# A change to a kernel

A Trainium2 kernel in Tile. Each change is traced through the code before it is run; then its result is given, and at the end why.

## The inputs

From the reference program:

~~~python
kernel_name = 'mk_seq_preln_d1_jaxref_r4_6d8ef3'
~~~

The reference program's inputs, by name, type and shape:

~~~text
L0_attn_x: float32 [8, 512, 512]
L0_attn_Wq: float32 [512, 512]
L0_attn_Wk: float32 [128, 512]
L0_attn_Wv: float32 [128, 512]
L0_attn_memory: float32 [128, 128]
L0_attn_memory_norm: float32 [128, 1]
L0_attn_memory_weight: float32 [1]
L0_ffn_router_w: float32 [16, 512]
L0_ffn_e_bias: float32 [16]
L0_ffn_gate_up_proj: float32 [16, 384, 512]
L0_ffn_down_proj: float32 [16, 512, 192]
L0_ffn_shared_gate_w: float32 [192, 512]
L0_ffn_shared_up_w: float32 [192, 512]
L0_ffn_shared_down_w: float32 [512, 192]
~~~

## The kernel

This version passes the check below. Parts that the changes do not touch are left out, as marked.

~~~python
from collections import deque
from contextlib import ExitStack, nullcontext
import concourse.bass as bass
import concourse.tile as tile
from concourse import mybir
from concourse.bass import ds
from concourse._compat import with_exitstack
F32 = mybir.dt.float32
F16 = mybir.dt.float16
BF16 = mybir.dt.bfloat16
I32 = mybir.dt.int32
U32 = mybir.dt.uint32
U16 = mybir.dt.uint16
# ... lines 14 to 16 left out
PSUM = bass.MemoryType.PSUM
DRAM = bass.MemoryType.DRAM
D = 512
S = 512
E = 16
I = 192
WS = 64.0
IWS = 1.0 / WS
SPAN = 64.0
XW = 1024 + 4 * E
SGW = 2 * I + E
GRP = 8
# ... lines 29 to 40 stand in the diff
C_J = C_ESEG + 16
C_LI = C_J + 16
C_SH = C_LI + 16
C_UT = C_SH + 16
C_P = C_UT + 128
C_TOT = C_P + 1
P_BLK = 0
# ... lines 48 to 53 left out
def geometry(nb):
    ntok = nb * S
# ... lines 56 to 59 left out
def body(ctx, tc, x, wqkv, memn, mw, rw, ebias, wgu, wdn, sgu, sdn, cst, pst, tio, out, dbg=None, nb=8):
    nc = tc.nc
    NTOK, SEG, NT = geometry(nb)
    NROW = E * SEG + 128
    con = ctx.enter_context(tc.tile_pool(name="con", bufs=1))
    dr = ctx.enter_context(tc.tile_pool(name="dr", bufs=1, space=DRAM))
# ... lines 66 to 69 left out
    half = con.tile([128, 2], F32, name="half")
    nc.vector.memset(half, 0.5)
    cmx = con.tile([128, 1], F32, name="cmx")
    nc.vector.memset(cmx, 0.0)
    xp_d = dr.tile([NTOK, D], F32, name="xp_d")
    q_d = dr.tile([nb, 4, 512, 512], F16, name="q_d")
    k_d = dr.tile([nb, 512, 512], F16, name="k_d")
    v_d = dr.tile([nb, 128, 4, 2, 128], F32, name="v_d")
    xs_d = dr.tile([NROW, XW], U16, name="xs_d")
# ... lines 79 to 89 stand in the diff
    def layernorm_stats(pool, src, n, tag):
        st = pool.tile([128, n, 6], F32, name=f"st{tag}")
        mv = pool.tile([128, n, 2], F32, name=f"mv{tag}")
        rs = pool.tile([128, n], F32, name=f"rs{tag}")
        for i in range(n):
            nc.vector.bn_stats(st[:, i, :], src[:, i, :])
            nc.vector.bn_aggr(mv[:, i, :], st[:, i, :])
        nc.gpsimd.tensor_scalar(rs, mv[:, :, 1], 1e-5, None, ALU.add)
        nc.gpsimd.tensor_tensor(rs, rs, mhalf[:, 0:n], ALU.pow)
        return mv, rs
    with ExitStack() as c0:
# ... lines 101 to 115 left out
        def normalize(b, t):
# ... lines 117 to 121 left out
            row = a3.tile([128, 1024], F16, name="row", bufs=4)
            nc.vector.tensor_scalar(mv[:, 0, 0:1], mv[:, 0, 0:1], -1.0, None, ALU.mult)
            nc.gpsimd.tensor_scalar(xn, x4[:, t, :], mv[:, 0, 0:1], rs[:, 0:1], ALU.add, ALU.mult)
# ... lines 125 to 130 left out
        with tc.manual_schedule(engines={EN.SP, EN.Activation, EN.DVE, EN.Pool}):
# ... lines 132 to 146 left out
            def first_norm(t, mv, rs):
                xn = a2.tile([128, 512], F32, name="xn", bufs=3)
                row = a3.tile([128, 1024], F16, name="row", bufs=4)
                nc.vector.tensor_scalar(xn, x4[:, t, :], mv[:, 0, 0:1], rs[:, 0:1], ALU.subtract, ALU.mult)
# ... lines 151 to 156 left out
            for t in range(4):
                first_norm(t, *st.pop(t))
                if t < 2:
                    st[t + 2] = first_stats(t + 2)
            for c in range(4):
                nc.vector.scalar_tensor_tensor(wl[:, c, :], wf[c], WS, wh[:, c, :], ALU.mult, ALU.subtract)
            if nb > 1:
# ... lines 164 to 170 left out
        nc.vector.tensor_scalar(wcol, wcol, 1.0, None, ALU.add)
        nc.vector.reciprocal(wcol, wcol)
        vscale = con.tile([128, 1], F32, name="vscale")
        nc.vector.tensor_scalar(vscale, wcol, -IWS, IWS, ALU.mult, ALU.add)
        nc.vector.tensor_scalar(mm[:, 0:128], mm[:, 0:128], wcol, None, ALU.mult)
# ... lines 176 to 183 left out
        for g in range(4):
            q2 = w0.tile([128, 2, 512], F16, name=f"qlp{g}")
            nc.vector.tensor_scalar(q2[:, 1, :], zero, pc[:, P_COL + 4 + g : P_COL + 5 + g], None, ALU.add)
            qlp.append(q2)
        blk = w0.tile([128, 64], BF16, name="blk")
        nc.vector.tensor_copy(blk, pc[:, P_BQ : P_BQ + 64])
        def project(ps, xT, f0):
            terms = [(wh, c, k) for c in range(4) for k in (c, 4 + c)] + [(wl, c, c) for c in range(4)]
            for n, (w, c, k) in enumerate(terms):
                nc.tensor.matmul(ps, w[:, c, f0 : f0 + 128], xT[:, k, :], start=n == 0, stop=n == 11)
        def memory_part(b, g, sg, more=0):
            x4 = x4s[b]
            me = a2.tile([128, 4, 128], F32, name="me")
            for u in range(2):
# ... lines 198 to 206 left out
                nc.vector.tensor_tensor(
                    me[:, 2 * u : 2 * u + 2, :], am[:, :, 0:128], rd.unsqueeze(2).to_broadcast([128, 2, 128]), ALU.mult
                )
            xc = x4[:, :, g * 128 : (g + 1) * 128]
            nc.gpsimd.tensor_tensor(xc, xc, me, ALU.add)
            if g == 3:
                nc.gpsimd.dma_start(xp_d[b * S : (b + 1) * S, :].rearrange("(t p) d -> p t d", p=128), x4)
        held, after = deque(), deque()
        for b in range(nb):
# ... lines 216 to 223 left out
            nc.vector.tensor_scalar(kb, kb, kb, 1.0 / (S * S), ALU.mult, ALU.mult)
            nc.vector.scalar_tensor_tensor(kl, kp, IWS, kh, ALU.mult, ALU.subtract)
            sqk = a2.tile([128, 512], BF16, name="sqk")
            nc.scalar.activation(sqk, kp, AF.Square, scale=IWS)
            nc.scalar.dma_start(kv[:, 0:4:2, :], kh.unsqueeze(1).to_broadcast([128, 2, 512]))
            nc.sync.dma_start(kv[:, 1, :], kl)
            sqs = []
            for g in range(4):
                qp = pp.tile([128, 512], F32, name="pj")
                project(qp, xT, g * 128)
                if after:
                    after.popleft()()
# ... lines 236 to 238 left out
                nc.vector.scalar_tensor_tensor(ql[:, 0, :], qp, IWS, qh, ALU.mult, ALU.subtract)
                sq = a2.tile([128, 512], BF16, name="sq", bufs=5)
                nc.scalar.activation(sq, qp, AF.Square, scale=IWS)
                sqs.append(sq)
                if g == 0 and b + 2 < nb:
                    late = load_x(b + 2, 4)
                if b + 1 < nb:
                    normalize(b + 1, g)
                qv = q_d[b, g].rearrange("(f t) n -> f t n", t=4)
                nc.scalar.dma_start(qv[:, 0:2, :], qh.unsqueeze(1).to_broadcast([128, 2, 512]))
# ... lines 249 to 255 left out
                nc.vector.scalar_tensor_tensor(ex, ex, 1.0, th, ALU.add, ALU.mult)
                nc.vector.scalar_tensor_tensor(ex, ex, 2.0, th, ALU.add, ALU.mult)
                nc.vector.scalar_tensor_tensor(sg, qp, IWS, ex, ALU.mult, ALU.max)
                held.append((b, g, sg))
                if len(held) > 3:
                    memory_part(*held.popleft())
# ... lines 262 to 284 left out
            def bound(b=b, nx=nx, kb=kb, kv=kv):
# ... lines 286 to 291 left out
                nc.vector.tensor_scalar(qc[:, 0:2], qk[:, 1:3], qc[:, 2:3], None, ALU.mult)
                nc.gpsimd.tensor_tensor(qc[:, 0:2], qc[:, 0:2], half, ALU.pow)
                nc.vector.tensor_tensor(qc[:, 2:3], qc[:, 0:1], qc[:, 1:2], ALU.add)
                nc.vector.tensor_tensor(cmx, cmx, qc[:, 2:3], ALU.max)
                nc.vector.tensor_scalar(
                    qc[:, 3:4], qc[:, 0:1], pc[:, P_COL + 3 : P_COL + 4], pc[:, P_COL + 1 : P_COL + 2], ALU.mult, ALU.add
                )
                kc = kst[b % 2]
                nc.scalar.activation(
                    kc[:].rearrange("p (a n) -> p a n", a=4),
                    ones16.unsqueeze(1).to_broadcast([128, 4, 128]),
                    AF.Copy,
                    scale=qc[:, 3:4],
                )
                nc.sync.dma_start(kv[:, 3, :], kc)
            after.append(bound)
# ... lines 308 to 314 stand in the diff
            fl = con.tile([1, 2], F32, name="fl")
            fli = con.tile([1, 1], I32, name="fli")
            nc.vector.reduce_max(fl[:, 0:1], cp, AX.X)
            nc.vector.tensor_scalar(fl[:, 1:2], fl[:, 0:1], 0.25 * 1.02, SPAN, ALU.mult, ALU.is_le)
            nc.vector.tensor_copy(fli, fl[:, 1:2])
        with tc.issue_after(turned.ins):
            for more in range(1, len(held) + 1):
                memory_part(*held.popleft(), more)
    tight = nc.values_load(fli[0:1, 0:1], min_val=0, max_val=1, skip_runtime_bounds_check_because="it is a comparison")
    with tc.If(tight < 1):
        with ExitStack() as cg:
            gp = cg.enter_context(tc.tile_pool(name="gp", bufs=2))
            gs = cg.enter_context(tc.tile_pool(name="gs", bufs=4, space=PSUM))
            gt = cg.enter_context(tc.tile_pool(name="gt", bufs=2, space=PSUM))
            for b in range(nb):
                kt = gp.tile([128, 4, 512], F16, name="gk")
                nc.sync.dma_start(kt, k_d[b].rearrange("(j p) n -> p j n", p=128))
                for g in range(4):
                    qt = gp.tile([128, 4, 512], F16, name="gq")
                    nc.sync.dma_start(qt, q_d[b, g].rearrange("(j p) n -> p j n", p=128))
                    mt = gt.tile([8, 512], F32, name="mt")
                    for t in range(4):
                        mx = gp.tile([128, 8], F32, name="mx")
                        for h in range(8):
                            j, r = h // 2, 64 * (h % 2)
                            sp = gs.tile([128, 512], F32, name="sp")
                            nc.tensor.matmul(
                                sp, qt[r : r + 64, j, t * 128 : (t + 1) * 128], kt[r : r + 64, j, :], start=True, stop=True
                            )
                            nc.vector.reduce_max(mx[:, h : h + 1], sp, AX.X)
                        nc.tensor.transpose(mt[:, t * 128 : (t + 1) * 128], mx, ident)
                    m2 = gp.tile([8, 2, 512], F16, name="m2")
                    nc.vector.tensor_scalar(m2[:, 0, :], mt, -1.0 / 64.0, None, ALU.mult)
                    nc.vector.scalar_tensor_tensor(m2[:, 1, :], mt, -1.0 / 64.0, m2[:, 0, :], ALU.mult, ALU.subtract)
                    rows = q_d[b, g].rearrange("(h r) n -> h r n", r=64)
                    nc.sync.dma_start(rows[:, 19, :], m2[:, 0, :])
# ... lines 351 to 356 stand in the diff
    wp = ctx.enter_context(tc.tile_pool(name="wp", bufs=1))
    sg_w = wp.tile([128, 4 * 2 * SGW], F16, name="sg_w")
    sd_w = wp.tile([128, 1536], F16, name="sd_w")
    eb = wp.tile([128, 16], F32, name="eb")
    msum = wp.tile([128, 16], F16, name="msum")
    nc.vector.memset(msum, 0.0)
    ids = wp.tile([128, NTOK // 128], I32, name="ids")
# ... lines 364 to 374 left out
    sm = ctx.enter_context(tc.tile_pool(name="sm", bufs=2))
# ... lines 376 to 378 left out
    fill_d = dr.tile([128, XW], U16, name="fill_d")
    def behind(ins):
        return nullcontext() if ins is None else tc.issue_after(ins.ins)
# ... lines 382 to 386 left out
    both = []
    ROWS = "other rows of the sorted buffer"
    OUTS = "other rows of the output"
    def ffn_up(ps, xt, wt, w, reg=None):
        n = 0
        for c in range(4):
            for xk, wo in ((c, 0), (c, 1), (4 + c, 0)):
                o = (2 * c + wo) * w
                rhs = wt[:, o : o + w] if reg is None else wt[:, ds(reg + o, w)]
                m = nc.tensor.matmul(ps, xt[:, xk, :], rhs, start=n == 0, stop=n == 11)
                n += 1
        return m
    def ffn_turn(pst, h):
        pt = pst.tile([128, 256], F32, name="m")
        nc.tensor.transpose(pt[:, 0:128], h[:, 0:128], ident)
        nc.tensor.transpose(pt[:, 128:256], h[:, 128:256], ident)
        hh = sm.tile([128, 256], F16, name="hh")
        hl = sm.tile([128, 256], F16, name="hl")
        nc.scalar.activation(hh, pt, AF.Copy)
        nc.vector.tensor_tensor(hl, pt, hh, ALU.subtract)
        return hh, hl
    def ffn_down(psy, hh, hl, wt, reg=None):
        py = psy.tile([128, 512], F32, name="m")
        for i, (l, o, r) in enumerate(
# ... lines 411 to 417 left out
        ):
            rhs = wt[0:r, o : o + 512] if reg is None else wt[0:r, ds(reg + o, 512)]
            last[PE] = nc.tensor.matmul(py, l, rhs, start=i == 0, stop=i == 4)
        return py
    def glu(ps, table):
        h = sm.tile([128, 256], F32, name="h")
        if table:
            nc.scalar.activation(h[:, 0:192], ps[:, 0:192], AF.Silu, scale=IWS)
            nc.vector.scalar_tensor_tensor(h[:, 0:192], ps[:, 192:384], IWS, h[:, 0:192], ALU.mult, ALU.mult)
        else:
            nc.scalar.activation(h[:, 0:192], ps[:, 0:192], AF.Tanh, scale=0.5 * IWS)
            nc.vector.scalar_tensor_tensor(h[:, 0:192], h[:, 0:192], 1.0, ps[:, 0:192], ALU.add, ALU.mult)
            nc.vector.scalar_tensor_tensor(h[:, 0:192], ps[:, 192:384], 0.5 * IWS * IWS, h[:, 0:192], ALU.mult, ALU.mult)
        nc.vector.tensor_copy(h[:, 192:256], h[:, 128:192])
        return h
    class List:
        def __init__(self, n, final):
            self.n, self.final, self.regs = n, final, {}
        def count(self, psm):
            ct = psm.tile([16, 1], F32, name="m")
            nc.tensor.matmul(ct, msum, ones16[:, 0:1], start=True, stop=True)
            ci = sm.tile([16, 1], I32, name="ci", bufs=1)
            nc.vector.tensor_scalar(ci, ct, 127.0 if self.final else 0.0, None, ALU.add)
            nc.vector.tensor_scalar(ci, ci, 7, None, ALU.arith_shift_right)
            self.av = av = sm.tile([16, 1], F32, name="av", bufs=1)
            nc.vector.tensor_tensor(av, ci, done, ALU.subtract)
            self.av16 = sm.tile([16, 1], F16, name="av16", bufs=1)
            nc.vector.tensor_copy(self.av16, av)
            self.from_ = done
            if self.final:
                self.from_ = sm.tile([16, 1], F32, name="from", bufs=1)
                nc.vector.scalar_tensor_tensor(self.from_, ct, 1.0 / 128.0, av, ALU.mult, ALU.subtract)
        def ends(self, psm):
# ... lines 451 to 457 left out
            cus = sm.tile([16, 3], F32, name="cus", bufs=1)
            nc.vector.tensor_copy(cus[:, 0:w], cu[:, 0:w])
            self.af = sm.tile([16, n], F32, name="af", bufs=1)
            nc.vector.tensor_scalar(self.af, tis[:, 0:n], cus[:, 0:1], None, ALU.is_ge)
            self.bc = sm.tile([16, 2], F32, name="bc", bufs=1)
# ... lines 463 to 465 left out
            nc.vector.tensor_scalar(self.bc[:, 0:1], self.bc[:, 0:1], 128.0, float(SEG), ALU.mult, ALU.add)
            self.cus = cus
            if self.final:
                self.left = sm.tile([1, 1], I32, name="left", bufs=1)
# ... lines 470 to 472 left out
        def rows(self, psm):
# ... lines 474 to 479 left out
            self.ei = sm.tile([1, n], I32, name="eif" if self.final else "ei", bufs=1 if self.final else 5)
            nc.vector.tensor_scalar(self.ei, er[:, 0, :], float(E - 1), None, ALU.min)
            d0 = sm.tile([1, 2], F32, name="d0", bufs=1)
            nc.vector.tensor_scalar(d0[:, 0:1], self.from_[0:1, :], 128.0, 128.0, ALU.mult, ALU.add)
            bf = sm.tile([1, n], F32, name="bf", bufs=1)
            nc.vector.scalar_tensor_tensor(bf, tis[0:1, 0:n], 128.0, er[:, 1, :], ALU.mult, ALU.add)
            self.bi = sm.tile([1, n], I32, name="bif" if self.final else "bi", bufs=1 if self.final else 5)
            nc.vector.tensor_scalar(self.bi, bf, d0[:, 0:1], float(E * SEG), ALU.add, ALU.min)
            if self.final:
                nc.vector.tensor_tensor(d0[:, 1:2], done[0:1, :], self.from_[0:1, :], ALU.subtract)
                nc.vector.tensor_tensor(bf, er[:, 2, :], tis[0:1, 0:n], ALU.subtract)
                of = sm.tile([1, n], F16, name="of", bufs=1)
                nc.vector.tensor_scalar(of, bf, d0[:, 1:2], 128.0, ALU.add, ALU.mult)
# ... lines 493 to 502 left out
        def values(self, what, engine, t, top):
            g = t // GRP
            key = (what, engine, g)
            if key not in self.regs:
                src = self.ei if what == "e" else self.bi
                with behind(last.get(engine)):
                    _, v = nc.values_load_multi_w_load_instructions(
                        src[0:1, g * GRP : min(self.n, g * GRP + GRP)],
                        engines=[engine],
                        min_val=0,
                        max_val=top,
                        skip_runtime_bounds_check_because="the list is clamped to the buffer and to the experts",
                    )
                self.regs[key] = v
            return self.regs[key][t - g * GRP]
    queue = deque()
    pipe = deque([None, None])
    SP, ACT, PE = mybir.EngineType.SP, mybir.EngineType.Activation, mybir.EngineType.PE
    class Page:
        def __init__(self, lst, t, nw, no, pool, keep=None):
            self.pool, self.keep = pool, keep
            self.lst, self.t, self.nw, self.no, self.stage, self.reg = lst, t, nw, no, 0, None
        def load(self, stage):
            if stage >= 1 and self.stage < 1:
                base = self.lst.values("b", SP, self.t, E * SEG)
                ev = self.lst.values("e", SP, self.t, E - 1)
                self.xr = rt.tile([128, 8, 128], F16, name="xr")
                i1 = nc.sync.dma_start_transpose(self.xr.bitcast(U16), xs_d[ds(base, 128), 0:1024])
                self.mt = rt.tile([128, 4], U16, name="mt", bufs=8)
                i2 = nc.sync.dma_start(self.mt, xs_d[ds(base, 128), ds(ev * 4 + 1024, 4)])
                last[SP] = i2
                for i in (i1, i2):
                    free_of(i, row_writes[self.nw :], ROWS)
                    row_reads.append(i)
                self.stage = 1
            if stage >= 2 and self.stage < 2 and self.keep is None:
                ea = self.lst.values("e", ACT, self.t, E - 1)
                self.wt = dwp.tile([128, 1536], F16, name="dw")
                last[ACT] = nc.scalar.dma_start(self.wt, dn_d[ds(ea, 1)].rearrange("o p n -> (o p) n"))
                self.stage = 2
        def up(self, psm, table):
            ep = self.lst.values("e", PE, self.t, E - 1)
            ps = psm.tile([128, 384], F32, name="m")
            last[PE] = ffn_up(ps, self.xr, gu, 384, ep * 3072)
            if self.keep is not None:
                self.wt, self.reg = self.keep, ep * 1536
            self.h = glu(ps, table)
        def store(self, py):
# ... lines 551 to 553 left out
            if self.lst.final:
                on = nc.vector.tensor_scalar(y, py, weight, self.lst.mask[:, self.t : self.t + 1], ALU.mult, ALU.mult)
            else:
                on = nc.vector.tensor_scalar(y, py, weight, None, ALU.mult)
            ids = [self.mt[:, 2:4].bitcast(I32)]
            n = len(out_adds)
            if n > 1:
                two = pool.tile([128, n], I32, name="two")
                with behind(on):
                    for k in range(n):
                        nc.vector.tensor_scalar(two[:, k : k + 1], ids[0], float(n), float(k), ALU.mult, ALU.add)
                ids = [two[:, k : k + 1] for k in range(n)]
            for k, adds in enumerate(out_adds):
                i = nc.gpsimd.indirect_dma_start(
# ... lines 568 to 573 left out
                    compute_op=ALU.add,
                )
                free_of(i, out_writes[self.no :], OUTS)
                for other in out_adds:
                    if other is not adds:
                        free_of(i, other[len(both) :], OUTS)
                adds.append(i)
    def advance(u, psu, pst, psy, table):
        a, b = pipe
        if u is not None:
            u.load(2)
            u.up(psu, table)
        if b is not None:
            b.halves = ffn_turn(pst, b.h)
        if a is not None:
            a.store(ffn_down(psy, *a.halves, a.wt, a.reg))
        for d, nxt in enumerate(list(queue)[0:2]):
            nxt.load(2 - d)
        pipe.popleft()
        pipe.append(u)
    with ExitStack() as c1:
        at = c1.enter_context(tc.tile_pool(name="at", bufs=2))
# ... lines 596 to 598 left out
        ps_v = c1.enter_context(tc.tile_pool(name="ps_v", bufs=1, space=PSUM))
        early = ExitStack()
        ps_x = early.enter_context(tc.tile_pool(name="ps_x", bufs=1, space=PSUM))
        ps_m = early.enter_context(tc.tile_pool(name="ps_e", bufs=1, space=PSUM))
        turns = 0
        wst = c1.enter_context(tc.tile_pool(name="wst", bufs=1))
        wloads, wjobs, wlate = deque(), deque(), deque()
        def stage(parts, n):
            box = []
            def fetch():
# ... lines 609 to 617 left out
                box.append(t)
            wloads.append(fetch)
            return box
        def split(box, o, n, hi, lo, p0=0, then=None):
            def job():
                src = box[0][:, o : o + n]
                nc.gpsimd.tensor_scalar(hi(), src, WS, 0.0, ALU.mult, ALU.add)
                def rest():
                    h = lo() if p0 else hi()
                    with behind(last.get("pv")):
                        nc.vector.scalar_tensor_tensor(lo(), src[p0:128, :], WS, h, ALU.mult, ALU.subtract)
                    if then is not None:
                        then()
                return rest
            wjobs.append((job, o == 0))
# ... lines 633 to 640 left out
        def add_down(src, keep, then):
            w = []
            def tile():
                if not w:
                    w.append(keep if keep is not None else wst.tile([128, 1536], F16, name="w16"))
                return w[0]
# ... lines 647 to 658 left out
        def weights(n):
            while wlate:
                wlate.popleft()()
            for _ in range(n):
                if wjobs:
                    job, first = wjobs.popleft()
                    if first and wloads:
                        wloads.popleft()()
                    wlate.append(job())
        def small_loads():
            nc.sync.dma_start(eb, ebias.partition_broadcast(128))
            nc.sync.dma_start(tis, tio[0:n_tis].partition_broadcast(16))
            fill = at.tile([128, 4, XW], U16, name="rows", bufs=1)[:, 0, :]
            nc.vector.memset(fill, 0)
            nc.vector.tensor_copy(
                fill[:, 1024:XW].bitcast(I32).rearrange("p (e k) -> p e k", k=2)[:, :, 1], fidx.to_broadcast([128, E])
            )
            nc.sync.dma_start(fill_d, fill)
            nc.sync.dma_start(xs_d[E * SEG : E * SEG + 128, :], fill)
            nc.sync.dma_start(out[NTOK : NTOK + 128, :], fill[:, 0:1024].bitcast(F32))
        def fill_before(e):
            with behind(last["ld"]):
                i = nc.sync.dma_start(xs_d[e * SEG : e * SEG + 128, :], fill_d)
# ... lines 682 to 688 stand in the diff
                turns += 1
                if ps_x is not None and turns % 3 == 0:
# ... lines 691 to 704 stand in the diff
                    vt[:, kc, 32 * h : 32 * h + 32],
                    pt[h // 2][:, h % 2, :],
# ... lines 707 to 734 stand in the diff
                xn = tf.tile([128, 512], F32, name="f32t")
                nc.vector.tensor_scalar(xn, xs[:, t % 2, :], mv[:, 0, 0:1], rs[:, 0:1], ALU.subtract, ALU.mult)
                rowf = rows[:, t, 0:1024].bitcast(F16)
                nc.vector.tensor_copy(rowf[:, 0:512], xn)
                nc.vector.tensor_tensor(rowf[:, 512:1024], xn, rowf[:, 0:512], ALU.subtract)
# ... lines 740 to 746 stand in the diff
                def load(self, stage):
                    pass
                def up(self, psm, table):
                    ps = psm.tile([128, SGW], F32, name="m")
                    ffn_up(ps, xts[self.t], sg_w, SGW)
                    self.h = glu(ps, table)
                    nc.scalar.activation(s[:, self.t, :], ps[:, 384:400], AF.Tanh, scale=0.5 * IWS)
                def store(self, py):
                    t = self.t
                    y = tf.tile([128, 512], F32, name="f32t")
                    nc.vector.scalar_tensor_tensor(y, py, IWS, x1[t // 2][:, t % 2, :], ALU.mult, ALU.add)
                    r0 = b * S + t * 128
                    i = nc.sync.dma_start(out[r0 : r0 + 128, :], y)
                    free_of(i, out_adds[0], OUTS)
                    out_writes.append(i)
# ... lines 762 to 808 stand in the diff
            return [Page(lst, t, len(row_writes), no, tf) for t in range(lst.n)]
        def fill(n):
            for _ in range(n):
                if queue:
                    advance(queue.popleft(), ps_m, ps_m, ps_m, False)
        def router(b, rows, s):
            sb = sm.tile([128, 4, 16], F32, name="sb", bufs=1)
            m8 = sm.tile([128, 4, 8], F32, name="m8", bufs=1)
            i8 = sm.tile([128, 4, 8], U32, name="i8", bufs=1)
            oh = sm.tile([128, 4, 4, 16], F32, name="oh", bufs=1)
            mk = sm.tile([128, 4, 16], F16, name="mk", bufs=1)
            def choose(t0=0, t1=4):
                f4 = [128, t1 - t0, 4, 16]
                w = slice(t0, t1)
                nc.vector.tensor_scalar(s[:, w], s[:, w], 0.5, 0.5, ALU.mult, ALU.add)
                nc.vector.tensor_tensor(
                    sb[:, w], s[:, w], eb.unsqueeze(1).to_broadcast([128, t1 - t0, 16]), ALU.add
                )
                for t in range(t0, t1):
                    nc.vector.max(m8[:, t, :], sb[:, t, :])
                    nc.vector.max_index(i8[:, t, :], m8[:, t, :], sb[:, t, :])
                nc.vector.tensor_copy(m8[:, w, 0:4], i8[:, w, 0:4])
                jx = cs[:, C_J : C_J + 16].unsqueeze(1).unsqueeze(1).to_broadcast(f4)
                nc.vector.tensor_tensor(oh[:, w], m8[:, w, 0:4].unsqueeze(3).to_broadcast(f4), jx, ALU.is_equal)
                with nc.allow_low_precision("sums of zeros and a one"):
                    nc.vector.reduce_sum(mk[:, w], oh[:, w].rearrange("p t k e -> p t e k"), AX.X)
            def weigh(t0=0, t1=4):
                n = t1 - t0
                f4 = [128, n, 4, 16]
                w = slice(t0, t1)
                pos = ps_m.tile([128, 4, 16], F32, name="m")[:, 0:n]
                for t in range(t0, t1):
                    nc.tensor.matmul(pos[:, t - t0, :], ones16, msum, start=True, stop=False)
                    for u in range(t0, t):
                        nc.tensor.matmul(pos[:, t - t0, :], ones16, mk[:, u, :], start=False, stop=False)
                    nc.tensor.matmul(pos[:, t - t0, :], ut16, mk[:, t, :], start=False, stop=True)
                nc.vector.tensor_tensor(s[:, w], s[:, w], mk[:, w], ALU.mult)
                ws = sm.tile([128, 4], F32, name="ws")[:, 0:n]
                nc.vector.reduce_sum(ws, s[:, w], AX.X)
                nc.vector.tensor_scalar(ws, ws, 1e-20, None, ALU.add)
                nc.vector.reciprocal(ws, ws)
                nc.vector.tensor_scalar(ws, ws, IWS, None, ALU.mult)
                meta = rows[:, w, 1024:XW].bitcast(F32).rearrange("p t (e k) -> p t e k", k=2)
                nc.vector.tensor_tensor(
                    meta[:, :, :, 0], s[:, w], ws.unsqueeze(2).to_broadcast([128, n, 16]), ALU.mult
                )
                nc.vector.tensor_copy(
                    meta.bitcast(I32)[:, :, :, 1],
                    ids[:, 4 * b + t0 : 4 * b + t1].unsqueeze(2).to_broadcast([128, n, 16]),
                )
                sl = sm.tile([128, 4, 16], F32, name="sl", bufs=1)[:, 0:n]
                eseg = cs[:, C_ESEG : C_ESEG + 16].unsqueeze(1).to_broadcast([128, n, 16])
                nc.vector.tensor_tensor(sl, pos, eseg, ALU.add)
                nc.vector.tensor_tensor(oh[:, w], oh[:, w], sl.unsqueeze(2).to_broadcast(f4), ALU.mult)
                slf = sm.tile([128, 4, 4], F32, name="slf", bufs=1)[:, 0:n]
                nc.vector.reduce_sum(slf, oh[:, w], AX.X)
                sli = sm.tile([128, 4, 4], I32, name="sli", bufs=2)[:, 0:n]
                nc.vector.tensor_copy(sli, slf)
                for t in range(t0, t1):
                    nc.vector.tensor_tensor(msum, msum, mk[:, t, :], ALU.add)
                return [lambda t=t: scatter(sli, t, t - t0) for t in range(t0, t1)]
            def scatter(sli, t, u):
                for k in range(4):
                    i = nc.gpsimd.indirect_dma_start(
                        xs_d,
                        bass.IndirectOffsetOnAxis(ap=sli[:, u, k : k + 1].bitcast(U32), axis=0),
                        rows[:, t, :],
                        None,
                        bounds_check=NROW - 1,
                        oob_is_err=True,
                    )
                    free_of(i, row_writes, ROWS)
# ... lines 881 to 943 stand in the diff
        while rests:
            rests.popleft()()
        while wjobs or wlate:
            weights(1)
        final = List(n_last, True)
        for part in (final.count, final.ends, final.rows):
            part(ps_m)
            fill(1)
    fin = ctx.enter_context(tc.tile_pool(name="fin", bufs=10))
    dn = None
    dloads = deque()
    def last_pages(lst, t0, t1, nw, no):
        with ExitStack() as c2:
# ... lines 957 to 959 left out
            old = len(queue)
            queue.extend(Page(lst, t, nw, no, fin, dn) for t in range(t0, t1))
            while queue:
                advance(queue.popleft(), ps_u, ps_t, ps_y, True)
                old -= 1
                for _ in range(DNL if old > 0 else E):
                    if dloads:
                        e = dloads.popleft()
                        with behind(last[SP]):
                            nc.sync.dma_start(dn[:, e * 1536 : e * 1536 + 1536], dn_d[e])
            for _ in range(2):
                advance(None, ps_u, ps_t, ps_y, True)
    n_main = n_last - SPARE
    last_pages(final, 0, n_main, len(row_writes), 4 * nb)
    left = nc.values_load(
        final.left[0:1, 0:1], min_val=0, max_val=NT, skip_runtime_bounds_check_because="it is a count of pages"
    )
    with tc.If(left > n_main):
        rest = List(SPARE, True)
        rest.ei, rest.bi = final.ei[:, n_main:n_last], final.bi[:, n_main:n_last]
        rest.mask = final.mask[:, n_main:n_last]
        last.clear()
        row_writes.clear()
        out_writes.clear()
        both.clear()
        for adds in out_adds:
            adds.clear()
        last_pages(rest, 0, SPARE, 0, 0)
# ... lines 988 to 1012 left out
def arrays_of(inputs):
    import numpy as np
    g = {k.split("_", 2)[2]: np.asarray(v) for k, v in inputs.items()}
    nb = g["x"].shape[0]
    ntok, seg, ntile = geometry(nb)
# ... lines 1018 to 1033 left out
    return {k: np.ascontiguousarray(v) for k, v in a.items()}, nb
def kernel(**inputs):
# ... lines 1036 to 1038 left out
    arrays, nb = arrays_of(inputs)
    ntok = nb * S
# ... lines 1041 to 1046 left out
    with tile.TileContext(nc, schedule_with_timeline_sim=True) as tc:
        body(tc, *args, o, nb=nb)
    r = run_bass_kernel_spmd(nc, [{f"in_{k}": a for k, a in arrays.items()}], core_ids=[0])
    return np.asarray(r.results[0]["out_0"])[:ntok].reshape(nb, S, D)
~~~

## The check

Each version is built for the chip and then run in the instruction-level simulator with its race detector on. The run must end, and the outputs must be finite and agree with the reference within bounds. A version can fail by a data race, a semaphore race, a deadlock, NaN or inf, wrong values, a read of memory that it has not written, or a refusal by the build. The simulator fills memory that was never written with NaN and refuses most reads of bytes that still belong to an earlier tile. Tile gives a tile its slot at its first write; tiles of one tag take their slots in the order in which the code first writes them, while other ready work may be reordered; a deadlock over slots is found when the kernel is built.

## Change 1, to the kernel above

~~~diff
--- before.py
+++ after.py
@@ -29,12 +29,11 @@
 FIRST = 1
 RATE = 0.75
 SPARE = 8
-KEEP = 0
 NOTH = 8
+NOTH2 = 8
 LAG = 1
 DNL = 2
 EARLY = 10
-FAST = 1000
 FILLS = (4, 1, 1, 1)
 C_ID = 0
 C_ESEG = C_ID + 128
@@ -79,11 +78,14 @@
     dn_d = dr.tile([E, 128, 1536], F16, name="dn_d")
     ld = ctx.enter_context(tc.tile_pool(name="ld", bufs=2))
     last = {}
-    def load(b, qg, g):
+    def load(b, qg, g, half):
         kt = ld.tile([128, 2, 512], F16, name="kt")
         nc.sync.dma_start(kt, k_d[b, g * 256 : (g + 1) * 256, :].rearrange("(j p) n -> p j n", p=128))
         qt = ld.tile([128, 2, 512], F16, name="qt")
-        nc.sync.dma_start(qt, q_d[b, qg, g * 256 : (g + 1) * 256, :].rearrange("(j p) n -> p j n", p=128))
+        n = slice(0, 512) if half is None else slice(256 * half, 256 * half + 256)
+        nc.sync.dma_start(
+            qt[:, :, 0 : n.stop - n.start], q_d[b, qg, g * 256 : (g + 1) * 256, n].rearrange("(j p) n -> p j n", p=128)
+        )
         vt = ld.tile([128, 4, 128], F32, name="vt")
         last["ld"] = nc.sync.dma_start(vt, v_d[b, :, :, g, :])
         return kt, qt, vt
@@ -308,7 +310,7 @@
         memory_part(*held.popleft())
         with tc.high_priority(offset=200):
             after.popleft()()
-        first = load(0, 0, 0)
+        first = load(0, 0, 0, None)
         with tc.high_priority(offset=200):
             cp = pn.tile([1, 128], F32, name="nrm")
             turned = nc.tensor.transpose(cp, cmx, ident)
@@ -351,6 +353,7 @@
                     nc.sync.dma_start(rows[:, 23, :], m2[:, 1, :])
             nc.sync.dma_start(first[1], q_d[0, 0, 0:256, :].rearrange("(j p) n -> p j n", p=128))
     cuts = {b: 16 * (b + 1) - 15 for b in range(FIRST, nb - 1)}
+    cuts[nb - 1] = 16 * nb - 8 - 15
     cuts = {b: n - cuts.get(b - 1, 0) for b, n in cuts.items()}
     n_last = NT - sum(cuts.values())
     n_tis = max([n_last] + list(cuts.values()))
@@ -682,7 +685,7 @@
             free_of(i, row_writes, ROWS)
             free_of(i, row_reads, ROWS)
             row_writes.append(i)
-        def scores(kt, qt, kc):
+        def scores(kt, qt, kc, half):
             nonlocal turns
             pt = []
             for j in range(2):
@@ -691,14 +694,34 @@
                     sp = ps_x.tile([128, 2, 512], F32, name="sx")
                 else:
                     sp = ps_s.tile([128, 2, 512], F32, name="sp")
-                for i in range(2):
-                    r = slice(64 * i, 64 * i + 64)
-                    nc.tensor.matmul(sp[:, i, :], kt[r, j, kc * 128 : (kc + 1) * 128], qt[r, j, :], start=True, stop=True)
+                if half is None:
+                    for i in range(2):
+                        r = slice(64 * i, 64 * i + 64)
+                        nc.tensor.matmul(
+                            sp[:, i, :], kt[r, j, kc * 128 : (kc + 1) * 128], qt[r, j, :], start=True, stop=True
+                        )
+                else:
+                    k0 = (2 * kc + j) * 128
+                    for h in range(4):
+                        r = slice(64 * (h % 2), 64 * (h % 2) + 64)
+                        o = sp[:, h // 2, 256 * (h % 2) : 256 * (h % 2) + 256]
+                        nc.tensor.matmul(o, kt[r, h // 2, k0 : k0 + 128], qt[r, h // 2, 0:256], start=True, stop=True)
                 p = pb.tile([128, 2, 512], F32, name="p")
                 nc.scalar.activation(p, sp, AF.Exp, scale=0.25)
                 pt.append(p)
             return pt
-        def values(pv, vt, kc, pt):
+        def values(pv, vt, kc, pt, half):
+            if half is not None:
+                for j in range(2):
+                    for h in range(4):
+                        nc.tensor.matmul(
+                            pv[32 * h : 32 * h + 32, 0:256],
+                            vt[:, 2 * kc + j, 32 * h : 32 * h + 32],
+                            pt[j][:, h // 2, 256 * (h % 2) : 256 * (h % 2) + 256],
+                            start=kc + j == 0,
+                            stop=kc + j == 2,
+                        )
+                return
             for h in range(4):
                 nc.tensor.matmul(
                     pv[32 * h : 32 * h + 32, :],
@@ -707,28 +730,32 @@
                     start=kc == 0,
                     stop=kc == 3,
                 )
-        def gather_heads(pv, qg, g, x1):
+        def gather_heads(pv, qg, g, x1, half):
+            t0, n = (0, 4) if half is None else (2 * half, 2)
             pe = tf.tile([128, 512], F32, name="f32t")
-            last["pv"] = nc.vector.tensor_copy(pe, pv)
+            last["pv"] = nc.vector.tensor_copy(pe[:, 0 : n * 128], pv[:, 0 : n * 128])
             def rest():
-                ptr = ps_m.tile([128, 4, 4, 32], F32, name="m")
-                for t in range(4):
+                ptr = ps_m.tile([128, 4, 4, 32], F32, name="m")[:, 0:n]
+                for t in range(n):
                     nc.tensor.transpose(ptr[:, t].rearrange("p h d -> p (h d)"), pe[:, t * 128 : (t + 1) * 128], ident)
-                rc = sm.tile([128, 4, 4], F32, name="rc")
+                rc = sm.tile([128, 4, 4], F32, name="rc")[:, 0:n]
                 nc.vector.reciprocal(rc, ptr[:, :, :, 16])
-                ad = sm.tile([128, 4, 4, 16], F32, name="ad", bufs=1)
-                nc.vector.tensor_tensor(ad, ptr[:, :, :, 0:16], rc.unsqueeze(3).to_broadcast([128, 4, 4, 16]), ALU.mult)
+                ad = sm.tile([128, 4, 4, 16], F32, name="ad", bufs=1)[:, 0:n]
+                nc.vector.tensor_tensor(ad, ptr[:, :, :, 0:16], rc.unsqueeze(3).to_broadcast([128, n, 4, 16]), ALU.mult)
                 f0 = qg * 128 + g * 64
-                for u in range(2):
-                    xc = x1[u][:, :, f0 : f0 + 64]
-                    nc.vector.tensor_tensor(xc, xc, ad[:, 2 * u : 2 * u + 2].rearrange("p t h d -> p t (h d)"), ALU.add)
+                for u in range(0, n, 2):
+                    xc = x1[(t0 + u) // 2][:, :, f0 : f0 + 64]
+                    nc.vector.tensor_tensor(xc, xc, ad[:, u : u + 2].rearrange("p t h d -> p t (h d)"), ALU.add)
             return rest
         soon = deque()
+        held = {}
         nothing = lambda: None
-        def after_batch(b, x1):
-            xts = []
-            rows = at.tile([128, 4, XW], U16, name="rows", bufs=1)
-            s = sm.tile([128, 4, 16], F32, name="s", bufs=1)
+        def after_batch(b, x1, half=None):
+            xts = {}
+            if half != 1:
+                held["rows"] = at.tile([128, 4, XW], U16, name="rows", bufs=1)
+                held["s"] = sm.tile([128, 4, 16], F32, name="s", bufs=1)
+            rows, s = held["rows"], held["s"]
             def norm_rows(t):
                 xs = x1[t // 2]
                 mv, rs = layernorm_stats(sm, xs[:, t % 2 : t % 2 + 1, :], 1, "1")
@@ -740,7 +767,7 @@
             def turn(t):
                 xt = at.tile([128, 8, 128], F16, name="xt", bufs=3)
                 nc.sync.dma_start_transpose(xt, rows[:, t, 0:1024].bitcast(F16))
-                xts.append(xt)
+                xts[t] = xt
             class Shared:
                 def __init__(self, t):
                     self.t, self.wt, self.reg = t, sd_w, None
@@ -762,47 +789,52 @@
             def shared(t):
                 pace["credit"] -= 1.0
                 advance(Shared(t), ps_m, ps_m, ps_m, False)
-            route = router(b, rows, s)
-            for t in range(4):
-                soon.append(lambda t=t: norm_rows(t))
-            for t in range(3):
-                soon.append(lambda t=t: turn(t))
-            soon.append(nothing)
-            soon.append(lambda: shared(0))
-            soon.append(lambda: turn(3))
-            for t in range(1, 4):
-                soon.append(lambda t=t: shared(t))
-            soon.extend([route[0], nothing, lambda: [f() for f in route[1]()]])
-            if b in cuts:
+            if half != 1:
+                held["route"] = router(b, rows, s)
+            choose, weigh = held["route"]
+            if half is None:
+                for t in range(4):
+                    soon.append(lambda t=t: norm_rows(t))
+                for t in range(3):
+                    soon.append(lambda t=t: turn(t))
+                soon.append(nothing)
+                soon.append(lambda: shared(0))
+                soon.append(lambda: turn(3))
+                for t in range(1, 4):
+                    soon.append(lambda t=t: shared(t))
+                soon.extend([choose, nothing, lambda: [f() for f in weigh()]])
+            elif half == 0:
+                for t in range(2):
+                    soon.append(lambda t=t: norm_rows(t))
+                for t in range(2):
+                    soon.append(lambda t=t: turn(t))
+                soon.append(nothing)
+                for t in range(2):
+                    soon.append(lambda t=t: shared(t))
+                soon.extend([lambda: choose(0, 2), lambda: [f() for f in weigh(0, 2)]])
+            if half != 1 and b in cuts:
                 lst = List(cuts[b], False)
                 soon.append(lambda: lst.count(ps_m))
                 soon.append(lambda: lst.ends(ps_m))
                 soon.append(lambda: lst.rows(ps_m))
-                soon.extend([nothing] * NOTH)
-                soon.append(lambda: queue.extend(pages(lst, 4 * (b + 1))))
-            if b == nb - 1:
-                soon.clear()
+                soon.extend([nothing] * (NOTH if half is None else NOTH2))
+                soon.append(lambda: queue.extend(pages(lst, 4 * (b + 1) if half is None else 4 * b + 2)))
+            if half == 1:
+                while soon:
+                    soon.popleft()()
                 both.extend(out_adds[0])
                 out_adds.append(list(both))
-                for t in range(2):
+                for t in range(2, 4):
                     norm_rows(t)
                     turn(t)
                 fill(FILLS[0])
-                for t in range(2):
-                    norm_rows(t + 2)
-                    if t == 0:
-                        turn(2)
+                for t in range(2, 4):
                     shared(t)
-                turn(3)
-                route[0](0, 2)
-                shared(2)
-                for f in route[1](0, 2):
-                    f()
-                    fill(FILLS[1])
-                shared(3)
-                route[0](2, 4)
+                choose(2, 4)
+                fill(FILLS[1])
+                later = weigh(2, 4)
                 fill(FILLS[2])
-                for f in route[1](2, 4):
+                for f in later:
                     f()
                     fill(FILLS[3])
         def pages(lst, no):
@@ -881,63 +913,64 @@
                     free_of(i, row_reads, ROWS)
                     row_writes.append(i)
             return choose, weigh
-        groups = [(b, qg, g) for b in range(nb) for qg in range(4) for g in range(2)]
+        groups = [(b, qg, g, None) for b in range(nb - 1) for qg in range(4) for g in range(2)]
+        groups += [(nb - 1, qg, g, half) for half in range(2) for qg in range(4) for g in range(2)]
+        steps = [(i, kc) for i, group in enumerate(groups) for kc in range(4 if group[3] is None else 2)]
         ops = {0: first}
         x1s = {}
         prev = None
         rests = deque([nothing] * (LAG))
         def finish(prev):
             i, kc, pv, pt = prev
-            b, qg, g = groups[i]
-            values(pv, ops[i][2], kc, pt)
-            if kc == 3:
+            b, qg, g, half = groups[i]
+            values(pv, ops[i][2], kc, pt, half)
+            if kc == (3 if half is None else 1):
                 del ops[i]
-                rest = gather_heads(pv, qg, g, x1s[b])
+                rest = gather_heads(pv, qg, g, x1s[b], half)
                 if (qg, g) == (3, 1):
-                    x1 = x1s.pop(b)
-                    return lambda: (rest(), after_batch(b, x1))
+                    x1 = x1s[b]
+                    return lambda: (rest(), after_batch(b, x1, half))
                 return rest
             return nothing
         pace = {"credit": 0.0}
         rate = [0.0 if b <= FIRST else RATE for b in range(nb)]
         n_jobs = len(wjobs)
         pairs = -(-n_jobs // (32 * min(nb, FIRST + 1) - 6))
-        for i, (b, qg, g) in enumerate(groups):
-            if (qg, g) == (0, 0):
+        for step, (i, kc) in enumerate(steps):
+            b, qg, g, half = groups[i]
+            if kc == 0 and (qg, g) == (0, 0) and half != 1:
                 x1s[b] = [x1p.tile([128, 2, 512], F32, name="x1") for _ in range(2)]
                 for u in range(2):
                     r0 = b * S + u * 256
                     nc.sync.dma_start(x1s[b][u], xp_d[r0 : r0 + 256, :].rearrange("(t p) d -> p t d", p=128))
-            if i == EARLY:
+            if i == EARLY and kc == 0:
                 early.close()
                 ps_x = None
                 ps_m = c1.enter_context(tc.tile_pool(name="ps_m", bufs=3, space=PSUM))
-            for kc in range(4):
-                if kc == 0:
-                    pv = ps_v.tile([128, 512], F32, name="pv")
-                if kc == 1 and i + 1 < len(groups):
-                    ops[i + 1] = load(*groups[i + 1])
-                cur = (i, kc, pv, scores(ops[i][0], ops[i][1], kc))
-                if len(rests) > LAG:
-                    rests.popleft()()
-                if prev is not None:
-                    rests.append(finish(prev))
-                prev = cur
-                if (i, kc) == (0, 1):
-                    small_loads()
-                if i == 0 and kc > 0:
-                    wloads.popleft()()
-                if i > 0:
-                    weights(pairs)
-                if b == 2 and (i * 4 + kc) % 2 == 0:
-                    fill_before((i * 4 + kc - 64) // 2)
-                for _ in range(2 if (4 * i + kc) % FAST == 0 else 1):
-                    if soon:
-                        soon.popleft()()
-                pace["credit"] = min(pace["credit"] + rate[b], 2.0)
-                if pace["credit"] >= 1.0 and len(queue) > (KEEP if b == nb - 1 else 0):
-                    advance(queue.popleft(), ps_m, ps_m, ps_m, False)
-                    pace["credit"] -= 1.0
+            if kc == 0:
+                pv = ps_v.tile([128, 512], F32, name="pv")
+            if kc == 1 and i + 1 < len(groups):
+                ops[i + 1] = load(*groups[i + 1])
+            cur = (i, kc, pv, scores(ops[i][0], ops[i][1], kc, half))
+            if len(rests) > LAG:
+                rests.popleft()()
+            if prev is not None:
+                rests.append(finish(prev))
+            prev = cur
+            if step == 1:
+                small_loads()
+            if i == 0 and kc > 0:
+                wloads.popleft()()
+            if i > 0:
+                weights(pairs)
+            if b == 2 and step % 2 == 0:
+                fill_before((step - 64) // 2)
+            if soon:
+                soon.popleft()()
+            pace["credit"] = min(pace["credit"] + rate[b], 2.0)
+            if pace["credit"] >= 1.0 and queue:
+                advance(queue.popleft(), ps_m, ps_m, ps_m, False)
+                pace["credit"] -= 1.0
         while soon:
             soon.popleft()()
         rests.append(finish(prev))
~~~

### Trace

1. Hunks in order.
 - Constants: `KEEP` and `FAST` go, `NOTH2 = 8` comes.
 - `load` takes `half`; tag `qt` keeps its shape and is filled to 256 columns.
 - `first = load(0, 0, 0, None)`.
 - `cuts[nb - 1]` is added, which changes `n_last`.
 - `scores`: for a half, four 256-column matmuls into one `sp` (two banks).
 - `values`: 256-column matmuls into `pv`.
 - `gather_heads`: slices of `pe`, `ptr`, `rc`, `ad`, `x1`.
 - `after_batch`: `held`, `xts` as a dict, two halves of the last batch.
 - Loop: `groups` with four fields, and `steps`.

2. Names. `half` was the tile `con.tile([128, 2], F32, name="half")`, and the step loop rebinds it. Does `bound`, which reads it by closure, see an integer? `bound` runs from `after.popleft()()` inside the c0 part, before the step loop binds anything. `held` was a deque there and becomes a dict later; `memory_part(*held.popleft())` also lies before. Both close. The last printed uses of `KEEP` and `FAST` are removed with them.

3. `load`, half 1: `n = slice(256, 512)`. The destination is `qt[:, :, 0:256]`, the source two row blocks by 256 columns, so the shapes agree. The remaining columns 256 to 511 are unwritten. Half `scores` reads `qt[r, h // 2, 0:256]` only, so no unwritten byte is read. The `None` path writes all 512.

4. Key coverage: `k0 = (2 * kc + j) * 128`. kc=0 gives 0 and 128, kc=1 gives 256 and 384: all four blocks once. `vt[:, 2 * kc + j, ...]` matches. In `values`, `start=kc + j == 0` holds only for (0,0). The sums 1, 1 and 2 follow, and stop comes at (1,1). Each head's output lies in its own 32-partition quadrant, so one head's start clears no other head's bits. Head h is written at bank `h // 2`, column `256 * (h % 2)`, and read back at the same place from `pt[j]`. The arithmetic is right.

5. Banks in half `scores`. `sp` is [128, 2, 512] fp32: 2048 bytes per middle index, one bank each. Before, i=0 read rows 0 to 63 and wrote bank 0, and i=1 read rows 64 to 127 and wrote bank 1. By hand now:
 - h=0: rows 0:64, `sp[:, 0, 0:256]`, bank 0.
 - h=1: rows 64:128, `sp[:, 0, 256:512]`, bank 0.
 - h=2: rows 0:64, bank 1, columns 0:256.
 - h=3: rows 64:128, bank 1, columns 256:512.
 h=0 and h=1 have K=64 at start partitions 0 and 64, so they are different row tiles, adjacent on the queue, and write all four quadrants of one bank. Does something order them?

6. No Tile wait separates them: both come from TensorE, and one queue carries them. Tile gives two TensorE instructions queue order only, which its own description excepts across row tiles. "TensorE: Matmul & The Clock Gate" in the Trainium skill says matmuls in different row groups run concurrently, starting about 4 ns apart. "PSUM — Partial Sum Buffer" says different row tiles may not access one bank at the same time and that software must synchronise them. It measured two such writes raising the collision error at four or more fp32 columns. Here there are 256 columns and no intervening instruction. The page's permission for different column tiles does not apply, since both outputs span partitions 0 to 127. The conflict stands.

7. Does it occur in every run? `groups += [(nb - 1, qg, g, half) ...]` gives 16 groups, each with 2 values of kc and 2 of j, hence 64 calls of the four-matmul block. Each block has the pairs h=0/h=1 and h=2/h=3, so 128 pairs. Neither an input value nor the `tc.If` decides it.

8. `gather_heads` for a half: `pe[:, 0:256]` is written from `pv[:, 0:256]`, and transposes t=0,1 read columns 0:256. `ad` is [128,2,4,16] and `rc` broadcasts to it. u=0 gives `x1[(t0 + 0) // 2]`, which is `x1[0]` for half 0 and `x1[1]` for half 1. Nothing stale is read.

9. `cuts` with nb=8: b=6 gives 97 and b=7 gives 128 - 8 - 15 = 105, so the new list holds 105 - 97 = 8 pages. After seven and a half batches, 7.5 * 512 * 4 / 128 = 120 pages' worth of rows exist. The fractions over 16 experts sum to less than 16 pages and to an integer, so at most 15 are lost: at least 105 full pages, and the list never names an unfilled one.

10. Order of `soon`. Batch 6 appends 13 + 3 + 3 + 8 + 1 = 28 items; half 0 of batch 7 has 16 steps. The leftovers stay ahead of half 0's 9 + 12 = 21 items, first in first out. Half 1 begins its tail with `while soon: soon.popleft()()`, so choose(0,2), weigh(0,2) and the list come before `norm_rows(2)`. `held["rows"]` is a new tile first written by batch 7's `norm_rows(0)`, behind batch 6's scatters. The single-buffer tag forms no cycle in the printed lines.

11. Exemptions. Pages of the new list get `no` = 4*7+2 = 30. Output writes 0 to 29 are the tiles through token tile 1 of batch 7, and they stay ordered; writes 30 and 31 belong to tiles 2 and 3, absent from that list. `nw` is taken after weigh(0,2) scattered, so these row writes remain ordered too. Does second-half routing overwrite choices? `choose(2, 4)` and `weigh(2, 4)` use their own slices, with `msum` already holding tiles 0 and 1. These close.

12. Weighing: arithmetic, list sizes, exemptions and names hold. The one fault is step 6, unordered writes by row tiles 0 and 64 into one PSUM bank, met at the first half group of batch 7 on any schedule. The forecast is a PSUM bank conflict reported as a race; what could spare the version is only a checker that does not model row tiles.

Verdict before the run: it fails with a data race (chance of passing: 13 in 100).

### Result

The version failed with a data race.

~~~text
PsumBankConflict: PSUM bank conflict (core 0): PE WRITE(sp_16565) and the earlier PE WRITE(sp_16565) both use PSUM bank 0, partitions 0-31, and nothing orders them: the earlier instruction is PE instruction #8360 and engine PE is only synchronized with PE instructions through #8314. PSUM collision: two Tensor Engine matmuls from different row tiles (stationary operands at SBUF partitions 0 and 64, tiling mode 64x128) write the same PSUM bank quadrant (partitions 0-127 and 0-127) without ordering. The PE array runs different row tiles of one tiling mode concurrently; on trn2 this is NRT error 1004 (PSUM_COLLISION) at 4 or more fp32 columns per matmul and silently wrong sums at 1-2 columns.
Prior Instruction I-16566 :  PE Matmult wait:S[Activation_49]>=881 out=[dt.float32@sp_16565_set:[[1024, 128], [1, 256]]] in=[dt.float16@qt_16299_set:[[1024, 64], [1, 256]], dt.float16@kt_16297_set:[[1024, 64], [1, 128]]] start_tensor_calc=True stop_tensor_calc=True tile_size=(64, 128) tile_position=(0, 0) ldweights=False 
Current Instruction I-16567 :  PE Matmult out=[dt.float32@sp_16565_set+256:[[1024, 128], [1, 256]]] in=[dt.float16@qt_16299_set+65536:[[1024, 64], [1, 256]], dt.float16@kt_16297_set+65536:[[1024, 64], [1, 128]]] start_tensor_calc=True stop_tensor_calc=True tile_size=(64, 128) tile_position=(64, 0) ldweights=False 
~~~

## Trying a fix

Step 6 found it. Instructions I-16566 and I-16567 are h=0 and h=1 of the half branch: tile_position (0, 0) and (64, 0), with outputs at sp_16565 offsets 0 and 256, both in bank 0. Here each bank of `sp` is to receive one row tile only.

~~~diff
--- before.py
+++ after.py
@@ -705,5 +705,5 @@
                     for h in range(4):
                         r = slice(64 * (h % 2), 64 * (h % 2) + 64)
-                        o = sp[:, h // 2, 256 * (h % 2) : 256 * (h % 2) + 256]
+                        o = sp[:, h % 2, 256 * (h // 2) : 256 * (h // 2) + 256]
                         nc.tensor.matmul(o, kt[r, h // 2, k0 : k0 + 128], qt[r, h // 2, 0:256], start=True, stop=True)
                 p = pb.tile([128, 2, 512], F32, name="p")
@@ -718,5 +718,5 @@
                             pv[32 * h : 32 * h + 32, 0:256],
                             vt[:, 2 * kc + j, 32 * h : 32 * h + 32],
-                            pt[j][:, h // 2, 256 * (h % 2) : 256 * (h % 2) + 256],
+                            pt[j][:, h % 2, 256 * (h // 2) : 256 * (h // 2) + 256],
                             start=kc + j == 0,
                             stop=kc + j == 2,
~~~

Heads 0 and 2 share row tile 0 and fill bank 0; heads 1 and 3 share row tile 64 and fill bank 1. All 1024 columns are still written, and values reads the swapped places. A later start clears bits, not finished data. No space or instruction is added. The remaining risk is a later fault in the half-batch routing or its ordering exemptions, which the first stop hid; the trace makes that less likely. Chance of passing: 82 in 100.

The patched version passed the check.

The run confirms that the two swapped indices remove the reported conflict and that no second fault stood behind it in the check; the patched version was not run on a chip. The patch cures the fault: each bank of `sp` now takes one row tile, with no wait added and no overlap or part of the change given up. The printed code shows no other place to mend.

## Why change 1 failed

The deciding rule comes from the message and from the Trainium skill's PSUM page: different row tiles of one tiling mode may not write one bank quadrant at once, and software must order them. Disjoint columns do not help. Before the change `sp[:, i, :]` protected these lines, with one bank per row tile. A chip would be harmed too: the skill page measured error 1004 at four or more fp32 columns. This kernel on a chip: not run.

The trace in hindsight. The forecast was right, and by the right cause: steps 5 and 6 decided it, and both hold. The counts agree on a recount: 16 half groups times 2 times 2 gives 64 blocks and 128 same-bank pairs; the new list has 105 - 97 = 8 pages; batch 6 appends 28 items. The first result settles step 12's one doubt, whether the checker models row tiles. That run stopped at this pair and left steps 8 to 11 open, except that the build before it had already found no deadlock over slots, which step 10 asks about. The patched version keeps the lines those steps closed and passed, so the check found no fault in them.

To carry over. When a change repacks several matmuls whose operands start at different partitions among 0, 32, 64 and 96 into shared PSUM tiles, tabulate row tile and tiling mode against bank and quadrant for each index; writes from two row tiles of one tiling mode into one bank quadrant need an ordering, even with disjoint columns, or a bank for each row tile, as in the patch.
